# A change to a kernel

A Trainium2 kernel in raw Bass. Each change is traced through the code before it is run; then its result is given, and at the end why.

## The inputs

The reference program's inputs, by name, type and shape:

~~~text
x: float32 [4096, 256]
adj: float32 [4096, 4096]
L0_gnn_W: float32 [256, 256]
L0_gnn_b: float32 [256]
L1_gnn_W: float32 [256, 256]
~~~

## The kernel

This version passes the check below. Parts that the changes do not touch are left out, as marked.

~~~python
from contextlib import ExitStack
import concourse.bass as bass
from concourse import mybir
P = 128
N = 4096
F = 256
T = N // P
C = 4
Q = T // C
W = C * P
CHUNKS = Q * Q
TAIL = Q - 2
K = T // 2
RAW = 3
BYTES = 9
RING = 3
HIDS = 8
BANKS = 8
POOLED = 6
KT = F // P
G = F + 4
# ... lines 22 to 29 left out
LN_EPS = 1e-5
EPS = 1e-10
ATANH_MAX = 0.99999988079071044921875
ATANH_TOP = 8.317766166719343
SERIES_BELOW = 0.25
SERIES = [2.0 / (2 * n + 1) for n in range(6)]
HALF_SERIES = [1.0 / (2 * n + 1) for n in range(6)]
GAP_MIN = 2.0 ** -23
SUM_MAX = 2.5
# ... lines 39 to 45 stand in the diff
    with ExitStack() as ctx:
        def sb(name, shape, dt=F32):
            return ctx.enter_context(nc.sbuf_tensor(name, shape, dt))
        def sem(name):
            return ctx.enter_context(nc.semaphore(name))
        feats = sb("feats", [P, T * (F + LW)], F32R)
        nodes = sb("nodes", [P, T, F])
# ... lines 53 to 61 left out
        junk = sb("junk", [P, F])
        deg_parts = sb("deg_parts", [P, T, Q])
        stats = sb("stats", [P, T, 6])
        moments = sb("moments", [P, T, 2])
        spread = sb("spread", [P, 2, T])
        roots = sb("roots", [P, 2, T])
        exponents = sb("exponents", [P, 2, T])
        halves = sb("halves", [P, 3, T])
        triple = sb("triple", [P, 3, T])
        triple_roots = sb("triple_roots", [P, 3, T])
        below = sb("below", [P, T], U32)
        one = {n: sb(n, [P, T]) for n in (
# ... lines 74 to 79 left out
        sums = wide[:, :].rearrange("p (t g) -> p t g", t=T)
        hid = nodes[:, T - HIDS:T, :]
        both = feats[:, 0:2 * T * F].rearrange("p (s t f) -> p s t f", s=2, t=T)
        high = feats[:, 0:T * F].rearrange("p (t f) -> p t f", t=T)
        low = feats[:, T * F:].rearrange("p (t g) -> p t g", t=T)
        banks = ctx.enter_context(nc.psum_tensor("banks", [P, BANKS, 512], F32))
# ... lines 86 to 88 left out
        hi_of_last = p_rows[:, 0, 0:F]
# ... lines 90 to 105 left out
        chunk_done = sem("chunk_done")
# ... lines 107 to 113 left out
        mx_done = sem("mx_done")
        mx_stored = sem("mx_stored")
        scale_ready = sem("scale_ready")
        hi1_done = sem("hi1_done")
        feats_ready = sem("feats_ready")
        sums_stored = sem("sums_stored")
# ... lines 120 to 125 stand in the diff
        pow_arg = sem("pow_arg")
        pow_done = sem("pow_done")
# ... lines 128 to 138 stand in the diff
        block = ctx.enter_context(nc.Block())
        @block.sync
        def _(sp):
            def load_xT(q):
                sp.dma_start(xT[:, q, :, :, :], x_cols[q]).then_inc(xT_landed[q], 16)
            def load_chunk(n):
                if RAW <= n < CHUNKS + RAW:
                    sp.wait_ge(marked, n - RAW + 1)
                if n >= CHUNKS + RAW:
                    sp.wait_ge(ring_ready, n - RAW + 1)
                source = adj_cols[(n % CHUNKS) // Q, n % Q]
                if n >= CHUNKS + TAIL * Q:
                    source = adj_tail[n // Q - Q - TAIL, n % Q]
                sp.dma_start(raw[:, n % RAW, :, :], source).then_inc(raw_landed[n % RAW], 16)
            sp.dma_start(xT[:, 0, 0:2, :, :], x_cols[0, :, 0:2, :, :]).then_inc(first_landed, 16)
            sp.dma_start(xT[:, 0, 2:C, :, :], x_cols[0, :, 2:C, :, :]).then_inc(xT_landed[0], 16)
# ... lines 155 to 163 left out
            for n in range(RAW, CHUNKS):
                load_chunk(n)
                if n in X_AGAIN:
                    g = X_AGAIN[n]
                    if g == 0:
                        sp.wait_ge(dense_done, T)
                    sp.dma_start(x_again[:, 8 * g:8 * (g + 1), :].rearrange("p (q c) f -> p q (c f)", c=C),
                                 x_rows[:, 2 * g:2 * (g + 1), :]).then_inc(x_landed[g], 16)
                if n == 50:
                    sp.dma_start(w1_sb[:, :, :], w1.rearrange("(k p) n -> p k n", p=P)).then_inc(w1_landed, 16)
            for n in range(CHUNKS, 2 * CHUNKS):
                load_chunk(n)
            for q in range(Q - 1):
# ... lines 177 to 187 stand in the diff
            pool.wait_ge(const_ready, 1)
            pool.affine_select(out=ident[:, :], in_=ident[:, :], compare_op=ALU.not_equal, fill=1.0, base=0,
                               pattern=[[-1, P]], channel_multiplier=1).then_inc(const_ready, 1)
            pool.memset(exponents[:, 0, :], -0.5)
            pool.memset(exponents[:, 1, :], 0.5)
            pool.memset(halves[:, :, :], 0.5)
            pool.memset(one["warm"][:, :], 0.5).then_inc(const_ready, 1)
            for t in range(T):
                pool.wait_ge(hi_done, t + 1)
                pool.tensor_tensor(both[:, 1, t, :], hid[:, t % HIDS, :], both[:, 0, t, :].bitcast(F32),
                                   ALU.subtract).then_inc(split_done, 1)
            for t in range(C * POOLED):
                pool.wait_ge(hi_stored, t + 1)
                pool.tensor_tensor(nodes[:, t, :], x1T[t % 2][:, 0:F], x1T[t % 2][:, F:2 * F], ALU.add)\
                    .then_inc(added, 1)
            class Asked:
                made = 0
            def power(dst, src, exponent):
                Asked.made += 1
                pool.wait_ge(pow_arg, Asked.made)
                pool.tensor_tensor(dst, src, exponent, ALU.pow).then_inc(pow_done, 1)
# ... lines 209 to 214 left out
            def high_features(q, weights):
                pool.wait_ge(scale_ready, weights)
                pool.wait_ge(chunk_done, CHUNKS - Q + q + 1)
                for t in range(C * q, C * (q + 1)):
                    pool.tensor_scalar(high[:, t, :], mx[:, t, :], one["scale"][:, t:t + 1], None, ALU.mult)\
# ... lines 220 to 228 left out
            length(2)
            high_features(3, 2)
            high_features(4, 3)
            spread_roots(Q - 1)
            length(3)
            high_features(5, 3)
# ... lines 235 to 246 stand in the diff
                made, warmed = 0, 0
            def warm(which):
                act.wait_ge(warmed, Asked.warmed) if Asked.warmed else None
                Asked.warmed += 1
                act.activation(one["warm"][:, 1:2], one["warm"][:, 0:1], which).then_inc(warmed, 1)
            def function(at, which, following):
                Asked.made += 1
                act.wait_ge(act_arg, Asked.made)
                act.activation(one["fun"][:, at], one["arg"][:, at], which).then_inc(act_done, 1)
                if following is not None:
                    warm(following)
            def high_part(t):
                act.wait_ge(hid_ready, t + 1)
                act.activation(both[:, 0, t, :], hid[:, t % HIDS, :], ACT.Copy).then_inc(hi_done, 1)
            def convert(n):
                if n < CHUNKS:
                    act.wait_ge(marked, n + 1)
                    src = marks[:, n % BYTES, :, :]
                else:
                    act.wait_ge(raw_landed[n % RAW], 16 * (n // RAW + 1))
                    src = raw[:, n % RAW, :, :]
                if n >= RING:
                    act.wait_ge(chunk_done, n - RING + 1)
                act.activation(ring[:, n % RING, :, :], src, ACT.Copy).then_inc(ring_ready, 1)
            def wait_tile(b, c):
                if c < C - 1:
                    act.wait_ge(tile_done, (C - 1) * b + c + 1)
                else:
                    act.wait_ge(chunk_done, Q * (b + 1))
            def store_high(b):
                for c in range(C):
# ... lines 278 to 283 left out
                    else:
                        act.activation(nodes[:, t, :], acc[:, c, 0:F], ACT.Copy).then_inc(hi_stored, 1)
# ... lines 286 to 292 left out
            def store_mx(u):
# ... lines 294 to 296 left out
                for h in range(2):
                    act.wait_ge(mx_stored, 3 * u + h + 1)
                    act.activation(junk[:, :], p_dense[:, u % 2, h * F:(h + 1) * F], ACT.Square,
                                   accum_out=one["mx_ss"][:, 2 * u + h:2 * u + h + 1]).then_inc(mx_stored, 1)
            def middle(q, between, before=None, after=None):
# ... lines 302 to 306 left out
                convert(between)
                store_x1T(2 * q + 1)
                if after is not None:
                    after()
                store_mx(2 * q)
            def store_sums(t):
                b, c = divmod(t, C)
                if b < TAIL:
                    wait_tile(Q + b, c)
                elif t == T - 1:
                    act.wait_ge(low_done, 1)
# ... lines 318 to 323 stand in the diff
                    act.activation(sums[:, t, 0:F], sums[:, t, 0:F], ACT.Relu, scale=one["sign"][:, t:t + 1])\
                        .then_inc(rectified, 1)
            act.dma_start(w0_sb[:, :, :], w0).then_inc(w0_landed, 16)
            act.dma_start(bias_sb[:, :], bias.rearrange("(a n) -> a n", a=1).broadcast_to((P, F)))\
                .then_inc(bias_landed, 16)
            act.wait_ge(const_ready, 3)
            warm(ACT.Copy)
            for t in range(T):
                high_part(t)
                if t in (13, 19, 25):
                    convert((t - 13) // 6)
            for n in range(RING, CHUNKS - 6):
                convert(n)
                if n % Q == 1 and n > Q:
                    store_high(n // Q - 1)
            warm(ACT.Ln)
# ... lines 340 to 342 left out
            function(slice(*WEIGHTS[0]), ACT.Tanh, None)
            middle(5, CHUNKS - 1, before=lambda: function(slice(*WEIGHTS[1]), ACT.Tanh, None))
            middle(6, CHUNKS)
            function(slice(*WEIGHTS[2]), ACT.Tanh, None)
            store_mx(2 * 7 - 1)
            store_high(Q - 1)
            convert(CHUNKS + 1)
            convert(CHUNKS + 2)
            convert(CHUNKS + 3)
            convert(CHUNKS + 4)
            convert(CHUNKS + 5)
            store_x1T(14)
            function(slice(*WEIGHTS[3]), ACT.Tanh, ACT.Ln)
            store_x1T(15)
            function(slice(*LENGTHS[1]), ACT.Ln, ACT.Tanh)
            store_mx(14)
            store_mx(15)
# ... lines 360 to 380 stand in the diff
                q, c = divmod(t, C)
                if t == 0:
                    pe.wait_ge(first_landed, 16)
                elif t == 2 or c == 0 and q > 0:
                    pe.wait_ge(xT_landed[q], 16)
                if t >= BANKS:
                    pe.wait_ge(hid_ready, t - BANKS + 1)
                for k in range(KT):
                    last = pe.matmul(banks[:, t % BANKS, 0:F], xT[:, q, c, k, :], w0_sb[:, k, :],
                                     start=(k == 0), stop=(k == KT - 1))
                last.then_inc(dense_done, 1)
            def chunk0(n, between):
# ... lines 393 to 396 left out
                for i in range(C):
# ... lines 398 to 404 left out
                    for c in range(C):
                        last = pe.matmul(acc[:, i, :].rearrange("p (s f) -> p s f", s=2),
# ... lines 407 to 409 left out
                    if i == C - 1:
                        last.then_inc(chunk_done, 1)
                    elif q == Q - 1:
                        last.then_inc(tile_done, 1)
                    between(i)
            def chunk1(m, between):
# ... lines 416 to 420 left out
                for i in range(C):
                    if q == 0:
                        if b == 0:
                            pe.wait_ge(sum_ready, C * (Q - 1 - POOLED) + i + 1)
                        else:
                            pe.wait_ge(sums_stored, C * (b - 1) + i + 1)
                    for c in range(C):
# ... lines 428 to 431 left out
                        last = pe.matmul(acc[:, i, 0:F], columns, high[:, t, :],
                                         start=False, stop=(t == T - 1))
                    if i == C - 1:
                        last.then_inc(chunk_done, 1)
                    elif q == Q - 1:
                        last.then_inc(tile_done, 1)
                    between(i)
            def chunk1_by_tile(m):
# ... lines 440 to 443 left out
                if half == 0:
                    pe.wait_ge(sums_stored, C * (b - 1) + i + 1)
                by_tile = ring[:, n % RING, :, :].rearrange("p c w -> p (c w)")
                for k in range(K):
# ... lines 448 to 450 left out
                    last = pe.matmul(acc[:, i, 0:F], columns, high[:, t, :], start=False, stop=(t == T - 1))
                last.then_inc(chunk_done, 1)
            def last_tile():
                i = C - 1
                pe.wait_ge(ring_ready, 2 * CHUNKS)
                pe.wait_ge(sums_stored, T - C)
# ... lines 457 to 459 left out
                for t in range(T):
                    last = pe.matmul(acc[:, i, 0:G], columns(t), low[:, t, 0:G], start=(t == 0), stop=(t == T - 1))
                last.then_inc(low_done, 1)
                for t in range(T):
                    last = pe.matmul(hi_of_last, columns(t), high[:, t, :], start=(t == 0), stop=(t == T - 1))
                    if t % K == K - 1:
                        last.then_inc(chunk_done, 1)
            def transpose_x1(u):
# ... lines 468 to 470 left out
                for h in range(2):
                    for k in range(KT):
                        last = pe.transpose(p_rows[:, u % 2, h * F + k * P:h * F + (k + 1) * P],
                                            nodes[:, 2 * u + h, k * P:(k + 1) * P], ident[:, :])
                last.then_inc(x1_transposed, 1)
            def dense1(u):
# ... lines 477 to 479 left out
                for h in range(2):
                    for k in range(KT):
                        last = pe.matmul(p_dense[:, u % 2, h * F:(h + 1) * F],
                                         x1T[u % 2][:, h * F + k * P:h * F + (k + 1) * P], w1_sb[:, k, :],
                                         start=(k == 0), stop=(k == KT - 1))
                last.then_inc(mx_done, 1)
# ... lines 486 to 514 left out
        def _(dve):
            class Steps:
                made = 0
            def link(ins):
                Steps.made += 1
                ins.then_inc(step, 1)
                dve.wait_ge(step, Steps.made)
            def begin(ins):
                Steps.made += 1
                ins.then_inc(step, 1)
                return Steps.made
            class Asked:
                pow, act = 0, 0
            def ask_power():
                Asked.pow += 1
                dve.sem_inc(pow_arg, 1)
                return Asked.pow
            def ask_function():
                Asked.act += 1
                dve.sem_inc(act_arg, 1)
# ... lines 535 to 541 left out
            def mark(n, columns=range(C)):
# ... lines 543 to 546 left out
                for c in columns:
                    last = dve.tensor_scalar(marks[:, n % BYTES, c, :], raw[:, n % RAW, c, :], 0.0, None,
                                             ALU.not_equal, ALU.add,
                                             accum_out=deg_parts[:, C * q + c, b:b + 1])
                if C - 1 in columns:
                    last.then_inc(marked, 1)
# ... lines 553 to 558 left out
            def degrees():
                dve.wait_ge(marked, CHUNKS)
                link(dve.tensor_reduce(one["deg"][:, :], deg_parts[:, :, :], axis=AXIS.X, op=ALU.add))
                link(dve.reciprocal(one["inv_deg"][:, :], one["deg"][:, :]))
            def moments_of(tiles):
                for t in tiles:
                    last = dve.bn_stats(stats[:, t, :], nodes[:, t, :])
                link(last)
                for t in tiles:
                    last = dve.bn_aggr(moments[:, t, :], stats[:, t, :])
                link(last)
# ... lines 570 to 573 left out
            def residuals(q):
# ... lines 575 to 579 left out
                for t in range(C * q, C * (q + 1)):
                    last = residual0(t)
# ... lines 582 to 588 left out
            def normalised(q, asked, columns=range(C)):
                dve.wait_ge(pow_done, asked)
                for t in [C * q + c for c in columns]:
                    dve.tensor_scalar(nodes[:, t, :], nodes[:, t, :], moments[:, t, 0:1], roots[:, 0, t:t + 1],
                                      ALU.subtract, ALU.mult).then_inc(x1_ready, 1)
            def ask_artanh(at, a):
                def c(n):
                    return one[n][:, at]
                link(dve.tensor_scalar(c("v1"), a, ATANH_MAX, None, ALU.min))
                dve.tensor_scalar(c("v2"), c("v1"), -1.0, 1.0, ALU.mult, ALU.add)
                link(dve.tensor_scalar(c("v3"), c("v1"), 1.0, None, ALU.add))
                link(dve.reciprocal(c("v2"), c("v2")))
                link(dve.tensor_tensor(c("arg"), c("v3"), c("v2"), ALU.mult))
                asked = ask_function()
                dve.tensor_scalar(below[:, at], c("v1"), SERIES_BELOW, None, ALU.is_lt)
                link(dve.tensor_tensor(c("v2"), c("v1"), c("v1"), ALU.mult))
                link(dve.tensor_scalar(c("v3"), c("v2"), SERIES[-1], None, ALU.mult))
                for s in SERIES[-2:0:-1]:
                    link(dve.scalar_tensor_tensor(out=c("v3"), in0=c("v3"), scalar=s, in1=c("v2"),
                                                  op0=ALU.add, op1=ALU.mult))
                link(dve.scalar_tensor_tensor(out=c("v3"), in0=c("v3"), scalar=SERIES[0], in1=c("v1"),
                                              op0=ALU.add, op1=ALU.mult))
                return asked
            def artanh2(at, asked):
                dve.wait_ge(act_done, asked)
# ... lines 614 to 626 left out
            def mx_lengths(g):
                first, end = WEIGHTS[g]
                at = slice(first, end)
                dve.wait_ge(mx_stored, 3 * end // 2)
                link(dve.tensor_scalar(one["mx_square"][:, at], one["mx_ss"][:, at], EPS * EPS, None, ALU.max))
                return ask_power()
            def weigh(g, asked):
                at = slice(*WEIGHTS[g])
                def c(n):
                    return one[n][:, at]
                dve.wait_ge(pow_done, asked)
                link(dve.tensor_tensor(c("arg"), c("mx_norm"), c("ratio"), ALU.mult))
                tanh = ask_function()
                dve.tensor_scalar(c("v2"), c("mx_norm"), EPS, None, ALU.is_gt)
                link(dve.reciprocal(c("v1"), c("mx_norm")))
                link(dve.tensor_tensor(c("v2"), c("v1"), c("v2"), ALU.mult))
                dve.wait_ge(act_done, tanh)
                link(dve.tensor_tensor(c("v1"), c("fun"), c("v2"), ALU.mult))
                link(dve.tensor_tensor(c("v2"), c("v1"), c("v1"), ALU.mult))
                link(dve.tensor_tensor(c("v2"), c("v2"), c("mx_ss"), ALU.mult))
                link(dve.tensor_scalar(c("v2"), c("v2"), -1.0, 1.0, ALU.mult, ALU.add))
                link(dve.reciprocal(c("v2"), c("v2")))
                link(dve.tensor_scalar(c("v2"), c("v2"), 2.0, 1e-15, ALU.mult, ALU.max))
                dve.tensor_scalar(c("gamma1"), c("v2"), 1.0, None, ALU.subtract).then_inc(step, 1)
                Steps.made += 1
                link(dve.tensor_tensor(c("scale"), c("v1"), c("v2"), ALU.mult))
                dve.sem_inc(scale_ready, 1)
            def low_features(q):
                at = slice(C * q, C * (q + 1))
                dve.wait_ge(chunk_done, CHUNKS - Q + min(q + 2, Q))
# ... lines 657 to 659 left out
                dve.wait_ge(step, copied)
                dve.tensor_tensor(low[:, at, F + 2], one["gamma1"][:, at], low[:, at, F].bitcast(F32),
                                  ALU.subtract)
                for t in range(C * q, C * (q + 1)):
                    dve.wait_ge(hi1_done, t + 1)
                    last = dve.scalar_tensor_tensor(out=low[:, t, 0:F], in0=mx[:, t, :],
# ... lines 666 to 668 left out
                last.then_inc(feats_ready, 1)
            dve.memset(junk[:, :], 1.0).then_inc(ones_ready, 1)
# ... lines 671 to 682 left out
            asked = spreads(0)
# ... lines 684 to 688 left out
            asked = spreads(1)
            for q in range(2, Q - 1):
                residuals(q)
                normalised(q - 1, asked)
                asked = spreads(q)
            normalised(Q - 2, asked)
            logarithm = x1_lengths(0)
# ... lines 696 to 708 left out
            asked = spreads(Q - 1)
# ... lines 710 to 714 left out
            logarithm = x1_lengths(1)
# ... lines 716 to 720 left out
            def positive_square(t):
                dve.wait_ge(sums_stored, t + 1)
                return dve.scalar_tensor_tensor(out=x1T[0][:, (t % 2) * F:(t % 2 + 1) * F], in0=sums[:, t, 0:F],
                                                scalar=0.0, in1=sums[:, t, 0:F], op0=ALU.max, op1=ALU.mult,
                                                accum_out=one["pos_ss"][:, t:t + 1])
            def negative_square(t):
                return dve.scalar_tensor_tensor(out=x1T[1][:, (t % 2) * F:(t % 2 + 1) * F], in0=sums[:, t, 0:F],
                                                scalar=0.0, in1=sums[:, t, 0:F], op0=ALU.min, op1=ALU.mult,
                                                accum_out=one["neg_ss"][:, t:t + 1])
            def series(at):
                def c(n):
                    return one[n][:, at]
                roots_asked = ask_power()
                link(dve.copy_predicated(c("neg_ss"), below[:, at], c("pos_ss")))
                link(dve.tensor_scalar(triple[:, 2, at], c("neg_ss"), 1e-38, None, ALU.max))
                part_asked = ask_power()
                square = triple[:, 1, at]
                dve.tensor_scalar(below[:, at], square, SERIES_BELOW * SERIES_BELOW, None, ALU.is_lt)
                link(dve.tensor_scalar(c("v3"), square, HALF_SERIES[-1], None, ALU.mult))
                for s in HALF_SERIES[-2:0:-1]:
                    link(dve.scalar_tensor_tensor(out=c("v3"), in0=c("v3"), scalar=s, in1=square,
                                                  op0=ALU.add, op1=ALU.mult))
                return roots_asked, part_asked
            def squares(g):
                first, end = SECOND[g]
                at = slice(first, end)
                def c(n):
                    return one[n][:, at]
                alpha = sums[:, at, F + 1]
# ... lines 750 to 756 stand in the diff
                den = begin(dve.tensor_tensor(c("den"), sums[:, at, F], sums[:, at, F + 2], ALU.add))
                positive_square(end - 1)
                dve.wait_ge(step, den)
                begin(dve.scalar_tensor_tensor(out=c("den_size"), in0=c("den"), scalar=-1.0, in1=c("den"),
                                               op0=ALU.mult, op1=ALU.max))
                positive = begin(dve.tensor_scalar(c("positive"), c("den"), 0.0, None, ALU.is_ge))
                dve.scalar_tensor_tensor(out=c("alpha_size"), in0=alpha, scalar=-1.0, in1=alpha,
                                         op0=ALU.mult, op1=ALU.max)
                dve.wait_ge(step, positive)
                size = begin(dve.scalar_tensor_tensor(out=c("sign"), in0=alpha, scalar=0.0, in1=c("positive"),
                                                      op0=ALU.is_ge, op1=ALU.is_equal))
                dve.wait_ge(step, size)
                size = begin(dve.tensor_scalar(c("den_size"), c("den_size"), EPS, None, ALU.max))
                dve.tensor_scalar(below[:, at], c("sign"), 0.0, None, ALU.is_gt)
                square = begin(negative_square(end - 1))
                dve.wait_ge(step, size)
                size = begin(dve.reciprocal(c("inv_size"), c("den_size")))
                dve.wait_ge(step, square)
                dve.tensor_tensor(c("nom_ss"), c("pos_ss"), c("neg_ss"), ALU.add)
                dve.tensor_scalar(c("sign"), c("sign"), 0.5, None, ALU.subtract).then_inc(signs_ready, 1)
                dve.wait_ge(step, size)
                link(dve.tensor_tensor(c("v2"), c("inv_size"), c("inv_size"), ALU.mult))
                link(dve.scalar_tensor_tensor(out=c("v2"), in0=c("v2"), scalar=-1.0, in1=c("nom_ss"),
                                              op0=ALU.mult, op1=ALU.mult))
                dve.tensor_scalar(triple[:, 1, at], c("v2"), -1.0, 4.0 * EPS * EPS, ALU.mult, ALU.max)
                link(dve.tensor_scalar(triple[:, 0, at], c("v2"), 1.0, EPS, ALU.add, ALU.max))
                return series(at)
            def mapping(g, roots_asked, part_asked):
                at = slice(*SECOND[g])
                t_root, s_root, part_root = [triple_roots[:, i, at] for i in range(3)]
                def c(n):
                    return one[n][:, at]
                dve.wait_ge(pow_done, roots_asked)
                dve.scalar_tensor_tensor(out=c("gap"), in0=t_root, scalar=1.0, in1=s_root,
                                         op0=ALU.add, op1=ALU.subtract)
                gap = begin(dve.scalar_tensor_tensor(out=c("both"), in0=t_root, scalar=1.0, in1=s_root,
                                                     op0=ALU.add, op1=ALU.add))
                pull = begin(dve.reciprocal(c("pull"), s_root))
                dve.wait_ge(step, gap)
                gap = begin(dve.tensor_scalar(c("gap"), c("gap"), GAP_MIN, None, ALU.max))
                dve.scalar_tensor_tensor(out=c("v3"), in0=c("v3"), scalar=HALF_SERIES[0], in1=s_root,
                                         op0=ALU.add, op1=ALU.mult)
                dve.wait_ge(step, gap)
                link(dve.reciprocal(c("gap"), c("gap")))
                link(dve.scalar_tensor_tensor(out=c("arg"), in0=c("both"), scalar=SUM_MAX, in1=c("gap"),
                                              op0=ALU.min, op1=ALU.mult))
                logarithm = ask_function()
                link(dve.tensor_tensor(c("pull"), c("pull"), c("inv_size"), ALU.mult))
                dve.wait_ge(pow_done, part_asked)
                link(dve.scalar_tensor_tensor(out=c("reach"), in0=c("pull"), scalar=0.5, in1=part_root,
                                              op0=ALU.mult, op1=ALU.mult))
                dve.wait_ge(act_done, logarithm)
                link(dve.copy_predicated(c("fun"), below[:, at], c("v3")))
                link(dve.scalar_tensor_tensor(out=c("v1"), in0=c("fun"), scalar=2.0 * ATANH_TOP, in1=c("alpha_size"),
                                              op0=ALU.min, op1=ALU.mult))
                link(dve.scalar_tensor_tensor(out=c("v2"), in0=c("v1"), scalar=2.0 * ATANH_TOP, in1=c("reach"),
                                              op0=ALU.min, op1=ALU.mult))
                link(dve.tensor_scalar(c("arg"), c("v2"), EPS, None, ALU.max))
                tanh = ask_function()
                dve.scalar_tensor_tensor(out=c("pulled"), in0=c("v1"), scalar=2.0 * ATANH_TOP, in1=c("pull"),
                                         op0=ALU.min, op1=ALU.mult)
                link(dve.reciprocal(c("v2"), c("arg")))
                link(dve.tensor_tensor(c("v2"), c("v2"), c("pulled"), ALU.mult))
                dve.wait_ge(act_done, tanh)
                link(dve.tensor_tensor(c("factor"), c("fun"), c("v2"), ALU.mult))
            def residual1(t):
                dve.wait_ge(rectified, t + 1)
# ... lines 824 to 910 stand in the diff
    import concourse.bacc as _bacc
    from concourse import mybir as _mybir
    from concourse.bass_utils import run_bass_kernel_spmd as _run
    nc = _bacc.Bacc("TRN2", target_bir_lowering=False, num_devices=1, dynamic_dma_scratch_size=512)
    x, adj, w0, bias, w1 = [_np.asarray(inputs[n]) for n in _INS]
    laid = {
# ... lines 917 to 922 left out
        "bias": bias,
# ... lines 924 to 926 left out
    for name, a in laid.items():
        a = _np.ascontiguousarray(a)
        arrays[f"in_{name}_dram"] = a
        args.append(nc.dram_tensor(f"in_{name}_dram", a.shape, _mybir.dt.from_np(a.dtype), kind="ExternalInput").ap())
    args.append(nc.dram_tensor("out_0_dram", (N, F), F32, kind="ExternalOutput").ap())
# ... lines 932 to 934 left out
~~~

## The check

Each version is built for the chip and then run in the instruction-level simulator with its race detector on. The run must end, and the outputs must be finite and agree with the reference within bounds. A version can fail by a data race, a semaphore race, a deadlock, NaN or inf, wrong values, a read of memory that it has not written, or a refusal by the build. The simulator fills memory that was never written with NaN and refuses most reads of bytes that still belong to an earlier tile.

## Change 1, to the kernel above

~~~diff
--- before.py
+++ after.py
@@ -39,7 +39,8 @@
 X_AGAIN = {36: 0, 42: 1, 48: 2, 54: 3}
 LENGTHS = [(0, 28), (28, 32)]
 WEIGHTS = [(0, 8), (8, 16), (16, 24), (24, 28), (28, 32)]
-SECOND = [(0, 8), (8, 16), (16, 20), (20, 24), (24, 26), (26, 28), (28, 30), (30, 32)]
+SECOND = [(0, 8), (8, 16), (16, 20), (20, 25), (25, 27), (27, 29), (29, 31), (31, 32)]
+WOVEN = len(SECOND) - 2
 def adj_resnorm(nc, x, x_cols, adj_cols, adj_tail, w0, bias, w1, out):
     x_rows = x.rearrange("(q p c) f -> p q (c f)", p=P, c=C)
     out_rows = out.rearrange("(q p c) f -> q p (c f)", p=P, c=C)
@@ -120,6 +121,10 @@
         low_done = sem("low_done")
         rows_out = sem("rows_out")
         signs_ready = sem("signs_ready")
+        square_summed = sem("square_summed")
+        sum_of_last = sem("sum_of_last")
+        shift_ready = sem("shift_ready")
+        parts_squared = sem("parts_squared")
         rectified = sem("rectified")
         out_stored = sem("out_stored")
         step = sem("step")
@@ -128,11 +133,6 @@
         act_arg = sem("act_arg")
         act_done = sem("act_done")
         warmed = sem("warmed")
-        def parts_of(g):
-            first, end = SECOND[g]
-            if g < len(SECOND) - 1:
-                return [slice(first, end)]
-            return [slice(first, end - 1), slice(end - 1, end)]
         def end_of_tile(t):
             b, c = divmod(t, C)
             return Q * b + 2 * c + 1 if b >= TAIL else Q * b + Q - 1
@@ -177,11 +177,11 @@
                 sp.wait_ge(rows_out, C * (q + 1))
                 sp.dma_start(out_rows[q], nodes[:, C * q:C * (q + 1), :].rearrange("p c f -> p (c f)"))\
                     .then_inc(out_stored, 16)
-            for part in parts_of(len(SECOND) - 2) + parts_of(len(SECOND) - 1):
+            for part in (slice(T - C, T - 1), slice(T - 1, T)):
                 sp.wait_ge(rows_out, part.stop)
                 sp.dma_start(out_rows[Q - 1, :, (part.start % C) * F:((part.stop - 1) % C + 1) * F],
                              nodes[:, part, :].rearrange("p c f -> p (c f)")).then_inc(out_stored, 16)
-            sp.wait_ge(out_stored, 16 * (Q - 1 + 3))
+            sp.wait_ge(out_stored, 16 * (Q - 1 + 2))
         @block.gpsimd
         def _(pool):
             pool.memset(ident[:, :], 0.0).then_inc(const_ready, 1)
@@ -235,12 +235,24 @@
             high_features(6, 4)
             length(4)
             high_features(7, 5)
-            for g in range(len(SECOND)):
+            def two_roots(at):
+                power(triple_roots[:, 0:2, at], triple[:, 0:2, at], halves[:, 0:2, at])
+            def part_root(at):
+                power(triple_roots[:, 2, at], triple[:, 2, at], halves[:, 2, at])
+            def deviation(at):
+                power(one["rstd"][:, at], one["variance"][:, at], exponents[:, 0, at])
+            for g in range(WOVEN):
                 at = slice(*SECOND[g])
-                power(triple_roots[:, 0:2, at], triple[:, 0:2, at], halves[:, 0:2, at])
-                power(triple_roots[:, 2, at], triple[:, 2, at], halves[:, 2, at])
-                for part in parts_of(g):
-                    power(one["rstd"][:, part], one["variance"][:, part], exponents[:, 0, part])
+                two_roots(at)
+                part_root(at)
+                deviation(at)
+            pair, end = slice(*SECOND[WOVEN]), slice(T - 1, T)
+            two_roots(pair)
+            part_root(pair)
+            two_roots(end)
+            part_root(end)
+            deviation(pair)
+            deviation(end)
         @block.scalar
         def _(act):
             class Asked:
@@ -318,6 +330,9 @@
                 else:
                     act.wait_ge(chunk_done, CHUNKS + end_of_tile(t) + 1)
                 act.activation(sums[:, t, :], acc[:, c, 0:G], ACT.Copy).then_inc(sums_stored, 1)
+            def sum_square(t):
+                act.activation(junk[:, :], sums[:, t, 0:F], ACT.Square, accum_out=one["nom_ss"][:, t:t + 1])\
+                    .then_inc(square_summed, 1)
             def rectify(g):
                 act.wait_ge(signs_ready, g + 1)
                 for t in range(*SECOND[g]):
@@ -360,21 +375,39 @@
             convert(CHUNKS + 6)
             function(slice(*WEIGHTS[4]), ACT.Tanh, ACT.Ln)
             convert(CHUNKS + 7)
-            for m in range(Q, CHUNKS + 4):
-                if m < CHUNKS:
-                    convert(CHUNKS + m)
-                for g, (first, end) in enumerate(SECOND):
+            for m in range(Q, CHUNKS):
+                convert(CHUNKS + m)
+                for g, (first, end) in enumerate(SECOND[:WOVEN]):
                     at = slice(first, end)
                     if m == end_of_tile(end - 1) + 4:
                         rectify(g)
                         function(at, ACT.Ln, ACT.Tanh)
                         if end - first < 8:
-                            function(at, ACT.Tanh, ACT.Ln if g < len(SECOND) - 1 else None)
+                            function(at, ACT.Tanh, ACT.Ln)
                     if m == end_of_tile(end - 1) + 6 and end - first == 8:
                         function(at, ACT.Tanh, ACT.Ln)
                 for t in range(T):
-                    if m == min(end_of_tile(t) + 2, CHUNKS):
+                    if m == end_of_tile(t) + 2:
                         store_sums(t)
+                        if t >= SECOND[WOVEN][0]:
+                            act.wait_ge(sums_stored, t + 1)
+                            sum_square(t)
+            pair, end = slice(*SECOND[WOVEN]), slice(T - 1, T)
+            act.wait_ge(parts_squared, 1)
+            rectify(WOVEN)
+            store_sums(T - 1)
+            function(pair, ACT.Ln, ACT.Tanh)
+            function(pair, ACT.Tanh, ACT.Ln)
+            act.wait_ge(sum_of_last, 1)
+            sum_square(T - 1)
+            act.wait_ge(parts_squared, 2)
+            rectify(WOVEN + 1)
+            function(end, ACT.Ln, ACT.Tanh)
+            function(end, ACT.Tanh, None)
+            act.wait_ge(shift_ready, 1)
+            for t in range(pair.start, pair.stop):
+                act.activation(nodes[:, t, :], nodes[:, t, :], ACT.Identity, bias=one["gap"][:, t:t + 1],
+                               scale=one["rstd"][:, t:t + 1]).then_inc(rows_out, 1)
         @block.tensor
         def _(pe):
             def hidden(t):
@@ -750,7 +783,7 @@
                 for t in range(first, end - 1):
                     positive_square(t)
                     last = negative_square(t)
-                    if t % 2 == 1:
+                    if (t - first) % 2 == 1 and t < end - 2:
                         link(last)
                 link(last)
                 dve.wait_ge(sums_stored, end)
@@ -824,87 +857,174 @@
                 return dve.scalar_tensor_tensor(out=nodes[:, t, :], in0=sums[:, t, 0:F],
                                                 scalar=one["factor"][:, t:t + 1], in1=nodes[:, t, :],
                                                 op0=ALU.mult, op1=ALU.add)
-            def last_pair():
-                t, u = T - 2, T - 1
-                first = begin(residual1(t))
-                second = begin(residual1(u))
-                dve.wait_ge(step, first)
-                link(dve.bn_stats(stats[:, t, :], nodes[:, t, :]))
-                first = begin(dve.bn_aggr(moments[:, t, :], stats[:, t, :]))
-                dve.wait_ge(step, second)
-                second = begin(dve.bn_stats(stats[:, u, :], nodes[:, u, :]))
-                dve.wait_ge(step, first)
-                first = begin(dve.tensor_scalar(one["variance"][:, t:t + 1], moments[:, t, 1:2], LN_EPS, None, ALU.add))
-                dve.wait_ge(step, second)
-                second = begin(dve.bn_aggr(moments[:, u, :], stats[:, u, :]))
-                dve.wait_ge(step, first)
-                asked = [ask_power()]
-                dve.wait_ge(step, second)
-                link(dve.tensor_scalar(one["variance"][:, u:u + 1], moments[:, u, 1:2], LN_EPS, None, ALU.add))
-                asked.append(ask_power())
-                return asked
             def mapped(g):
-                asked = []
-                for part in parts_of(g):
-                    for t in range(part.start, part.stop):
-                        last = residual1(t)
-                    link(last)
-                    moments_of(range(part.start, part.stop))
-                    link(dve.tensor_scalar(one["variance"][:, part], moments[:, part, 1], LN_EPS, None, ALU.add))
-                    asked.append(ask_power())
-                return asked
-            def last_norm(g, asked):
-                for part, power in zip(parts_of(g), asked):
-                    dve.wait_ge(pow_done, power)
-                    for t in range(part.start, part.stop):
-                        dve.tensor_scalar(nodes[:, t, :], nodes[:, t, :], moments[:, t, 0:1], one["rstd"][:, t:t + 1],
-                                          ALU.subtract, ALU.mult).then_inc(rows_out, 1)
-            def signs_of_last():
-                at = slice(T - 2, T)
+                at = slice(*SECOND[g])
+                for t in range(at.start, at.stop):
+                    last = residual1(t)
+                link(last)
+                moments_of(range(at.start, at.stop))
+                link(dve.tensor_scalar(one["variance"][:, at], moments[:, at, 1], LN_EPS, None, ALU.add))
+                return ask_power()
+            def normalise(t):
+                dve.tensor_scalar(nodes[:, t, :], nodes[:, t, :], moments[:, t, 0:1], one["rstd"][:, t:t + 1],
+                                  ALU.subtract, ALU.mult).then_inc(rows_out, 1)
+            def after(made):
+                dve.wait_ge(step, made)
+            def asking_power(ins):
+                Asked.pow += 1
+                ins.then_inc(pow_arg, 1)
+                return Asked.pow
+            def asking_function(ins):
+                Asked.act += 1
+                ins.then_inc(act_arg, 1)
+                return Asked.act
+            def signs(at):
                 def c(n):
                     return one[n][:, at]
                 alpha = sums[:, at, F + 1]
-                dve.wait_ge(sums_stored, T)
-                link(dve.tensor_tensor(c("den"), sums[:, at, F], sums[:, at, F + 2], ALU.add))
-                positive = begin(dve.tensor_scalar(c("positive"), c("den"), 0.0, None, ALU.is_ge))
+                den = begin(dve.tensor_tensor(c("den"), sums[:, at, F], sums[:, at, F + 2], ALU.add))
+                dve.scalar_tensor_tensor(out=c("alpha_size"), in0=alpha, scalar=-1.0, in1=alpha,
+                                         op0=ALU.mult, op1=ALU.max)
+                after(den)
                 size = begin(dve.scalar_tensor_tensor(out=c("den_size"), in0=c("den"), scalar=-1.0, in1=c("den"),
                                                       op0=ALU.mult, op1=ALU.max))
-                dve.scalar_tensor_tensor(out=c("alpha_size"), in0=alpha, scalar=-1.0, in1=alpha,
-                                         op0=ALU.mult, op1=ALU.max)
-                dve.wait_ge(step, positive)
+                positive = begin(dve.tensor_scalar(c("positive"), c("den"), 0.0, None, ALU.is_ge))
+                after(size)
+                size = begin(dve.tensor_scalar(c("den_size"), c("den_size"), EPS, None, ALU.max))
+                after(positive)
                 sign = begin(dve.scalar_tensor_tensor(out=c("sign"), in0=alpha, scalar=0.0, in1=c("positive"),
                                                       op0=ALU.is_ge, op1=ALU.is_equal))
-                dve.wait_ge(step, size)
-                link(dve.tensor_scalar(c("den_size"), c("den_size"), EPS, None, ALU.max))
+                after(size)
                 size = begin(dve.reciprocal(c("inv_size"), c("den_size")))
-                dve.wait_ge(step, sign)
+                after(sign)
                 link(dve.tensor_scalar(below[:, at], c("sign"), 0.0, None, ALU.is_gt))
-                dve.tensor_scalar(c("sign"), c("sign"), 0.5, None, ALU.subtract)
-                dve.wait_ge(step, size)
-                link(dve.scalar_tensor_tensor(out=c("inv_square"), in0=c("inv_size"), scalar=-1.0, in1=c("inv_size"),
-                                              op0=ALU.mult, op1=ALU.mult))
-            def squares_of_last():
-                at = slice(T - 2, T)
+                dve.tensor_scalar(c("sign"), c("sign"), 0.5, None, ALU.subtract).then_inc(signs_ready, 1)
+                after(size)
+                return begin(dve.scalar_tensor_tensor(out=c("inv_square"), in0=c("inv_size"), scalar=-1.0,
+                                                      in1=c("inv_size"), op0=ALU.mult, op1=ALU.mult))
+            def lengths(at, summed):
                 def c(n):
                     return one[n][:, at]
-                dve.wait_ge(chunk_done, 2 * CHUNKS)
-                link(dve.tensor_tensor(sums[:, T - 1, 0:F], hi_of_last, sums[:, T - 1, 0:F], ALU.add))
-                positive_square(T - 1)
-                link(negative_square(T - 1))
-                link(dve.tensor_tensor(c("nom_ss"), c("pos_ss"), c("neg_ss"), ALU.add))
+                dve.wait_ge(square_summed, summed)
                 link(dve.tensor_tensor(c("v2"), c("nom_ss"), c("inv_square"), ALU.mult))
-                dve.tensor_scalar(triple[:, 1, at], c("v2"), -1.0, 4.0 * EPS * EPS, ALU.mult, ALU.max)\
-                    .then_inc(signs_ready, 1)
-                link(dve.tensor_scalar(triple[:, 0, at], c("v2"), 1.0, EPS, ALU.add, ALU.max))
-                return series(at)
-            for g in range(len(SECOND) - 1):
+                dve.tensor_scalar(triple[:, 1, at], c("v2"), -1.0, 4.0 * EPS * EPS, ALU.mult, ALU.max)
+                return asking_power(dve.tensor_scalar(triple[:, 0, at], c("v2"), 1.0, EPS, ALU.add, ALU.max))
+            def part(at):
+                link(dve.copy_predicated(one["neg_ss"][:, at], below[:, at], one["pos_ss"][:, at]))
+                asked = asking_power(dve.tensor_scalar(triple[:, 2, at], one["neg_ss"][:, at], 1e-38, None, ALU.max))
+                dve.tensor_scalar(below[:, at], triple[:, 1, at], SERIES_BELOW * SERIES_BELOW, None, ALU.is_lt)
+                return asked
+            def logarithm(at, roots, root_of_part):
+                t_root, s_root, p_root = [triple_roots[:, i, at] for i in range(3)]
+                square = triple[:, 1, at]
+                def c(n):
+                    return one[n][:, at]
+                def term(s):
+                    return begin(dve.scalar_tensor_tensor(out=c("v3"), in0=c("v3"), scalar=s, in1=square,
+                                                          op0=ALU.add, op1=ALU.mult))
+                sum_ = begin(dve.tensor_scalar(c("v3"), square, HALF_SERIES[5], None, ALU.mult))
+                dve.wait_ge(pow_done, roots)
+                gap = begin(dve.scalar_tensor_tensor(out=c("gap"), in0=t_root, scalar=1.0, in1=s_root,
+                                                     op0=ALU.add, op1=ALU.subtract))
+                dve.scalar_tensor_tensor(out=c("both"), in0=t_root, scalar=1.0, in1=s_root, op0=ALU.add, op1=ALU.add)
+                after(sum_)
+                sum_ = term(HALF_SERIES[4])
+                after(gap)
+                gap = begin(dve.tensor_scalar(c("gap"), c("gap"), GAP_MIN, None, ALU.max))
+                pull = begin(dve.reciprocal(c("pull"), s_root))
+                after(sum_)
+                sum_ = term(HALF_SERIES[3])
+                after(gap)
+                gap = begin(dve.reciprocal(c("gap"), c("gap")))
+                after(sum_)
+                sum_ = term(HALF_SERIES[2])
+                after(gap)
+                asked = asking_function(dve.scalar_tensor_tensor(out=c("arg"), in0=c("both"), scalar=SUM_MAX,
+                                                                 in1=c("gap"), op0=ALU.min, op1=ALU.mult))
+                after(sum_)
+                sum_ = term(HALF_SERIES[1])
+                after(pull)
+                pull = begin(dve.tensor_tensor(c("pull"), c("pull"), c("inv_size"), ALU.mult))
+                after(sum_)
+                dve.scalar_tensor_tensor(out=c("v3"), in0=c("v3"), scalar=HALF_SERIES[0], in1=s_root,
+                                         op0=ALU.add, op1=ALU.mult)
+                dve.wait_ge(pow_done, root_of_part)
+                after(pull)
+                link(dve.scalar_tensor_tensor(out=c("reach"), in0=c("pull"), scalar=0.5, in1=p_root,
+                                              op0=ALU.mult, op1=ALU.mult))
+                return asked
+            def tangent(at, logged):
+                def c(n):
+                    return one[n][:, at]
+                dve.wait_ge(act_done, logged)
+                link(dve.copy_predicated(c("fun"), below[:, at], c("v3")))
+                link(dve.scalar_tensor_tensor(out=c("v1"), in0=c("fun"), scalar=2.0 * ATANH_TOP, in1=c("alpha_size"),
+                                              op0=ALU.min, op1=ALU.mult))
+                link(dve.scalar_tensor_tensor(out=c("v2"), in0=c("v1"), scalar=2.0 * ATANH_TOP, in1=c("reach"),
+                                              op0=ALU.min, op1=ALU.mult))
+                asked = asking_function(dve.tensor_scalar(c("arg"), c("v2"), EPS, None, ALU.max))
+                link(dve.scalar_tensor_tensor(out=c("pulled"), in0=c("v1"), scalar=2.0 * ATANH_TOP, in1=c("pull"),
+                                              op0=ALU.min, op1=ALU.mult))
+                link(dve.reciprocal(c("v2"), c("arg")))
+                return asked, begin(dve.tensor_tensor(c("v2"), c("v2"), c("pulled"), ALU.mult))
+            def factors(at, mapped_to, pulled):
+                dve.wait_ge(act_done, mapped_to)
+                after(pulled)
+                return begin(dve.tensor_tensor(one["factor"][:, at], one["fun"][:, at], one["v2"][:, at], ALU.mult))
+            def variances(at):
+                return asking_power(dve.tensor_scalar(one["variance"][:, at], moments[:, at, 1], LN_EPS, None, ALU.add))
+            for g in range(WOVEN):
                 mapping(g, *squares(g))
-                last_norm(g, mapped(g))
-            positive_square(T - 2)
-            negative_square(T - 2)
-            signs_of_last()
-            mapping(len(SECOND) - 1, *squares_of_last())
-            last_norm(len(SECOND) - 1, last_pair())
+                asked = mapped(g)
+                dve.wait_ge(pow_done, asked)
+                for t in range(*SECOND[g]):
+                    normalise(t)
+            pair, end = slice(*SECOND[WOVEN]), slice(T - 1, T)
+            first, second = range(pair.start, pair.stop)
+            positive_square(first)
+            negative_square(first)
+            dve.wait_ge(sums_stored, pair.stop)
+            after(signs(pair))
+            two_roots = lengths(pair, 2)
+            positive_square(second)
+            negative_square(second).then_inc(parts_squared, 1)
+            dve.wait_ge(parts_squared, 1)
+            root_of_part = part(pair)
+            logged = logarithm(pair, two_roots, root_of_part)
+            mapped_to, pulled = tangent(pair, logged)
+            dve.wait_ge(sums_stored, T)
+            inverse = signs(end)
+            after(factors(pair, mapped_to, pulled))
+            residual1(first)
+            moved = begin(residual1(second))
+            dve.wait_ge(chunk_done, 2 * CHUNKS)
+            dve.tensor_tensor(sums[:, T - 1, 0:F], hi_of_last, sums[:, T - 1, 0:F], ALU.add).then_inc(sum_of_last, 1)
+            after(moved)
+            stats_made = begin(dve.bn_stats(stats[:, first, :], nodes[:, first, :]))
+            after(inverse)
+            two_roots = lengths(end, 3)
+            positive_square(T - 1)
+            negative_square(T - 1).then_inc(parts_squared, 1)
+            dve.wait_ge(parts_squared, 2)
+            root_of_part = part(end)
+            logged = logarithm(end, two_roots, root_of_part)
+            mapped_to, pulled = tangent(end, logged)
+            stats_made = begin(dve.bn_stats(stats[:, second, :], nodes[:, second, :]))
+            dve.bn_aggr(moments[:, first, :], stats[:, first, :])
+            after(stats_made)
+            link(dve.bn_aggr(moments[:, second, :], stats[:, second, :]))
+            deviations = variances(pair)
+            after(factors(end, mapped_to, pulled))
+            link(residual1(T - 1))
+            stats_made = begin(dve.bn_stats(stats[:, T - 1, :], nodes[:, T - 1, :]))
+            dve.wait_ge(pow_done, deviations)
+            dve.scalar_tensor_tensor(out=one["gap"][:, pair], in0=moments[:, pair, 0], scalar=-1.0,
+                                     in1=one["rstd"][:, pair], op0=ALU.mult, op1=ALU.mult).then_inc(shift_ready, 1)
+            after(stats_made)
+            link(dve.bn_aggr(moments[:, T - 1, :], stats[:, T - 1, :]))
+            deviations = variances(end)
+            dve.wait_ge(pow_done, deviations)
+            normalise(T - 1)
 _INS = ["x", "adj", "L0_gnn_W", "L0_gnn_b", "L1_gnn_W"]
 def kernel(**inputs):
     import numpy as _np
~~~

### Trace

1. The diff, in order.
 - `SECOND` becomes (0,8),(8,16),(16,20),(20,25),(25,27),(27,29),(29,31),(31,32), with `WOVEN = 6`.
 - New semaphores are `square_summed`, `sum_of_last`, `shift_ready` and `parts_squared`. `parts_of` goes.
 - SP: the last output block goes out as tiles 28..30 on `rows_out >= 31`, then tile 31 on `rows_out >= 32`. The final wait is 16*9.
 - Pool: powers for groups 0..5, then roots, part, roots, part, deviation, deviation.
 - ACT: `sum_square` into `junk` and `nom_ss`; a new tail order; ACT normalises tiles 29 and 30.
 - DVE `squares`: the link condition changes.
 - DVE tail: rewritten with `signs`, `lengths`, `part`, `logarithm`, `tangent`, `factors`, `variances`.

2. ACT loop trips. `end_of_tile(7)` is 15, so group 0 is rectified at m=19. `end_of_tile(24)` is 49, so tile 24 is stored at m=51 and group 3 is rectified at m=53. `end_of_tile(28)` is 57, stored at m=59, with group 5 at m=61. Tiles 29 and 30 end at 59 and 61 and are stored at m=61 and m=63, the last trip. Tile 31 has its explicit `store_sums(T - 1)`. All 32 stores occur once, in order.

3. Does group 5 at m=61 wait on a later ACT instruction? `squares(5)` needs `sums_stored >= 29`, reached at m=59, and `signs_ready` reaches 6 from groups 0..5. No cycle there.

4. Scratch slots in `squares`. `positive_square` writes slot t%2. Group (20,25) runs 20, 21, link (21 < 23), then 22, 23, and the `link(last)` after the loop, then 24. Group (0,8) links after 1, 3, 5 and 6. Groups (25,27) and (27,29) have one tile and a link before the final tile. No slot is rewritten without a wait. In the tail, 29 uses slot 1, 30 slot 0 and 31 slot 1, the last after many step waits.

5. `junk` and `nom_ss`. `sum_square(29)` and `sum_square(30)` both write `junk`. Between them ACT stores tile 30 and waits `sums_stored >= 31`. That increment comes from a later instruction of the same strict FIFO engine, so the first square precedes it. Each `nom_ss` column of the pair and of tile 31 has its own ACT write, and DVE waits `square_summed` 2 or 3 before reading.

6. Is `sums` of the pair overwritten too early? `rectify(6)` follows `parts_squared >= 1`, carried by `negative_square(second)`, the last full-row DVE read of the pair. `signs(pair)` supplies the seventh `signs_ready`. For tile 31, DVE adds `hi_of_last` after `sums_stored >= 32` and `chunk_done >= 128`, incrementing `sum_of_last`; ACT squares it, and `lengths(end, 3)` waits for that square before `positive_square(T - 1)`. `rectify(7)` waits `parts_squared >= 2`. These accesses are closed.

7. DVE intermediates. In `signs`, `den`, both `den_size` steps, `positive`, `sign` and `inv_size` each have an `after` before their read. In `logarithm`, every `v3` term waits for the previous one; `gap` is waited before its max, its reciprocal and `arg`; `both` precedes increments already waited for. `link(reach)` also covers the final `v3`. In `tangent`, the link on `pulled` covers `arg` before the reciprocal. `part` reads `triple[:, 1, at]` after `parts_squared`, which comes from a later DVE instruction.

8. Requests. DVE asks powers as lengths(pair), part(pair), lengths(end), part(end), variances(pair), variances(end); Pool serves exactly that order. ACT functions run Ln, Tanh for the pair, then Ln, Tanh for the end, matching `asking_function`. The increments sit on the producing instructions. Could the first square of tile 31 block? ACT waits `sum_of_last` after the pair's Tanh, and DVE reaches the addition after that Tanh. PE's `last_tile` needs only 28 stores and all conversions in its printed lines. The tail makes progress.

9. Residual and moments. `residual1(first)` waits `rectified >= 30`, `residual1(second)` 31. The statistics of the first tile are covered by the links in `lengths(end, 3)` before `bn_aggr`. `link(bn_aggr(second))` precedes `variances(pair)`. The shift is `-mean * rstd`, and `scale * x + bias` then gives (x - mean)*rstd. ACT waits `shift_ready`; DVE had waited `pow_done`, so `rstd` is also visible. ScalarE allows per-partition scale and bias.

10. Who increments `rows_out`? Groups 0..5 give 29 increments from DVE. Then ACT gives one each for tiles 29 and 30, by `.then_inc(rows_out, 1)` in the loop after `act.wait_ge(shift_ready, 1)`. DVE gives one for tile 31 in `normalise(T - 1)`. SP reads tiles 28..30 on `rows_out >= 31`.

11. Are those last three increments ordered? After `shift_ready`, DVE runs `link(bn_aggr)` of tile 31, `variances(end)`, `dve.wait_ge(pow_done, deviations)` and `normalise(T - 1)`. None waits for ACT's two activations. Pool's `deviation(end)` waits only `pow_arg`. On the other side, ACT waits nothing after `shift_ready`. So 29 plus ACT's tile 29 plus DVE's tile 31 also makes 31, while tile 30 is still being written. The SP wait can be met by different increments, and the DMA would then read `nodes[:, 30, :]` before normalisation ends. The Trainium skill's overview page states that the engines run in parallel and synchronise only through semaphores, so the usual duration of the DVE chain gives no order.

12. Does the second wait repair it? `rows_out >= 32` needs all three, but it comes after the first DMA is issued. The wait for 31 is not protected. Earlier SP waits reach at most 28, all from DVE in order, and are sound. In the removed code every `rows_out` increment came from DVE, so the count named the tiles.

13. Remaining: `out_stored` receives 7 + 2 transfers, 144 in all, as waited. `hi_of_last` lies in `p_rows`, apart from the `acc` bank of the last store, and DVE reads it after the final `chunk_done`. The layout of the banks is left out. Reuse of `gap` for the shift follows its last logarithm read.

14. Weighing: arithmetic, power order and progress hold in the printed lines. The one open place is `rows_out`, incremented by two unordered engines before a wait for 31. On likely timing ACT's two short passes finish first, so values would probably be right, but the missing order exists on every schedule. The forecast is a semaphore race on that wait, with the data race on tile 30 as its consequence.

Verdict before the run: it fails with a semaphore race (chance of passing: 8 in 100).

### Result

The version failed with a semaphore race.

~~~text
SemaphoreRace: SP (I-335) waits for semaphore $142 rows_out >= 31, which can be met by DVE (I-6836) (incremented it to 29), Activation (I-1464) (incremented it to 30), Activation (I-1465) (incremented it to 31) and also by DVE (I-6836) (incremented it to 29), Activation (I-1464) (incremented it to 30), DVE (I-7017) (incremented it to 32): on hardware the wait may pass after either.
~~~

## Trying a fix

Step 11 found it: SP (I-335) waits `rows_out >= 31`, and DVE (I-7017), tile 31's normalisation, can stand in for Activation (I-1465), tile 30's. The repair keeps tile 31 out of that count; its own semaphore does so without delaying DVE behind ACT.

~~~diff
--- before.py
+++ after.py
@@ -121,4 +121,5 @@
         low_done = sem("low_done")
         rows_out = sem("rows_out")
+        last_row_out = sem("last_row_out")
         signs_ready = sem("signs_ready")
         square_summed = sem("square_summed")
@@ -178,6 +179,6 @@
                 sp.dma_start(out_rows[q], nodes[:, C * q:C * (q + 1), :].rearrange("p c f -> p (c f)"))\
                     .then_inc(out_stored, 16)
-            for part in (slice(T - C, T - 1), slice(T - 1, T)):
-                sp.wait_ge(rows_out, part.stop)
+            for part, counted, count in ((slice(T - C, T - 1), rows_out, T - 1), (slice(T - 1, T), last_row_out, 1)):
+                sp.wait_ge(counted, count)
                 sp.dma_start(out_rows[Q - 1, :, (part.start % C) * F:((part.stop - 1) % C + 1) * F],
                              nodes[:, part, :].rearrange("p c f -> p (c f)")).then_inc(out_stored, 16)
@@ -866,7 +867,7 @@
                 link(dve.tensor_scalar(one["variance"][:, at], moments[:, at, 1], LN_EPS, None, ALU.add))
                 return ask_power()
-            def normalise(t):
+            def normalise(t, counted=rows_out):
                 dve.tensor_scalar(nodes[:, t, :], nodes[:, t, :], moments[:, t, 0:1], one["rstd"][:, t:t + 1],
-                                  ALU.subtract, ALU.mult).then_inc(rows_out, 1)
+                                  ALU.subtract, ALU.mult).then_inc(counted, 1)
             def after(made):
                 dve.wait_ge(step, made)
@@ -1025,5 +1026,5 @@
             deviations = variances(end)
             dve.wait_ge(pow_done, deviations)
-            normalise(T - 1)
+            normalise(T - 1, last_row_out)
 _INS = ["x", "adj", "L0_gnn_W", "L0_gnn_b", "L1_gnn_W"]
 def kernel(**inputs):
~~~

`rows_out` now ends at 31: 29 increments from DVE, then two from ACT, which starts them after `shift_ready`, raised by a later DVE instruction. `last_row_out` gets one increment and is waited at 1, so neither count has a stand-in. The one new resource is a semaphore. The remaining risk is a second fault in the rewritten tail that the first message hid; the printed waits on `sums`, `junk` and the step values look closed. Chance of passing: 88 in 100.

The patched version passed the check.

The run confirms that the printed tail passes once tile 31 has its own count; the patched version was not run on a chip. The patch cures the fault and adds no order between ACT and DVE, so the overlap and the change's split of work remain. It gives up only one more semaphore. Moving ACT's two increments to a semaphore of their own, with SP's counts adjusted, would be another place to mend.

## Why change 1 failed

The deciding rule, that a wait must not be reachable by different increments when nothing orders them, is in the message; the lack of order is in the code. With increments of 1 each, as here, one left out of the count is safe only when it is ordered after the wait or after the increments that were counted, and tile 31's was neither.

A chip could be harmed too: the Trainium skill's architecture page says engines run in parallel and synchronise only through semaphores. A wrong output is possible, not certain; not run. In the earlier kernel every `rows_out` increment came from DVE, so the count named the tiles.

The trace in hindsight. The forecast was right, and steps 10 and 11 decided it. Step 6 is false where it calls `negative_square(second)` "the last full-row DVE read of the pair": `residual1` reads `sums[:, t, 0:F]` of both tiles later. That read follows `rectified`, by `dve.wait_ge(rectified, t + 1)`, so it is no hazard. The data race on tile 30 in step 14 was not reported separately; in the patched version `rows_out >= 31` orders that read, because tile 31 no longer adds to the count. The pass also supports, in the simulator, the conclusions of steps 2 to 9 that these accesses and counts are closed.

To carry over. When more than one engine raises a shared counter, check every wait on it. If each increment adds 1, the wait counts only some of them, and one that it leaves out is ordered neither after the wait nor after those that it counts, the count no longer names which tiles are done. A wait that needs every increment has no such stand-in.
